# A change to a kernel

A Trainium2 kernel in raw Bass. Each change is traced through the code before it is run; then its result is given, and at the end why.

## The inputs

From the reference program:

~~~python
kernel_name = 'mk_gps_d1_gnn_r8_930cc9'
~~~

The reference program's inputs, by name, type and shape:

~~~text
x: float32 [1250, 512]
src: int32 [41250]
dst: int32 [41250]
edge_weight: float32 [41250]
L0_gnn_W: float32 [512, 512]
L0_gnn_alpha: float32 []
L0_mix_W_qkv: float32 [512, 1536]
L0_mix_random_matrix: float32 [64, 32]
L0_mix_W_out: float32 [512, 512]
L0_mix_b_out: float32 [512]
L0_ffn_gate_w: float32 [8, 512]
L0_ffn_gate_b: float32 [8]
L0_ffn_w1: float32 [8, 512, 2048]
L0_ffn_b1: float32 [8, 2048]
L0_ffn_w2: float32 [8, 2048, 512]
L0_ffn_b2: float32 [8, 512]
~~~

## The kernel

This version passes the check below. Parts that the changes do not touch are left out, as marked.

~~~python
from contextlib import ExitStack
import concourse.bass as bass
from concourse import mybir
ALU = mybir.AluOpType
ACT = mybir.ActivationFunctionType
AX_X = mybir.AxisListType.X
F32 = mybir.dt.float32
F32R = mybir.dt.float32r
BF16 = mybir.dt.bfloat16
I32 = mybir.dt.int32
U32 = mybir.dt.uint32
P = 128
class Chain:
    def __init__(self, eng, sem):
        self.eng, self.sem, self.n = eng, sem, 0
    def __call__(self, ins):
        ins.then_inc(self.sem, 1)
        self.n += 1
        self.eng.wait_ge(self.sem, self.n)
class Region:
    def __init__(self, nc, start):
        self.nc, self.at = nc, -(-start // 32) * 32
    def __call__(self, name, shape, dt=F32):
        t = self.nc.alloc_sbuf_tensor_at(name, shape, dt, offset=self.at)
        size = mybir.dt.size(dt)
        for n in shape[1:]:
            size *= n
        self.at += -(-size // 32) * 32
        assert self.at <= self.nc.sbuf_usable_end, (name, self.at, self.nc.sbuf_usable_end)
        return t
def ds(start, size):
    return bass.ds(start, size)
def gps_layer(nc, x, src, dst, edge_weight, gnn_W, gnn_alpha, W_qkv, R_feat, W_out, b_out,
              gate_w, gate_b, w1, b1, w2, b2, out):
    N, D = x.shape
    E = src.shape[0]
    HD, FD = R_feat.shape
    NH = D // HD
    NE, _, HID = w1.shape
    TOPK = 2
    CAP = int(1.2 * N / NE)
    EPS = 1e-5
    TP = 125
    T = N // TP
    KD = D // P
    NF = NH * FD
    assert T * TP == N and TOPK == 2
    GC, WIN = 5, 26
    GE = GC * P
    FULL = E // GE
    TAIL = E - FULL * GE
    KEYS = T * WIN
    RING = 2
    PSR = 3
    GPI = 6
    TURNS = -(-E // (GE * GPI))
    G = TURNS * GPI
    assert GPI % RING == 0 and GPI % PSR == 0 and TURNS == T + 1 and 0 < TAIL and FULL < G
    NWIN = -(-N // WIN)
    AW = max(NWIN * WIN, N + WIN)
    SLOTS = 188
    SB = 96
    BLOCKS = (slice(0, SB), slice(SB, SLOTS))
    ROWS = 2 * SB
    TRASH = NE * ROWS
    HT = HID // P
    CH = 4
    NCH = HT // CH
    NP = 2 * NCH
    WR = 4
    LEAD = WR - 1
    assert SLOTS >= CAP and CH == KD and WR == NCH
    xg_rows = nc.dram_tensor("xg_rows", (TRASH + TOPK * N, D), F32, kind="Internal").ap()
    y_rows = nc.dram_tensor("y_rows", (NE * ROWS, D), F32, kind="Internal").ap()
    ctx = ExitStack()
    with ctx:
        def sem(name):
            return ctx.enter_context(nc.semaphore(name))
        bank = [ctx.enter_context(nc.psum_tensor(f"bank{i}", [P, 512], F32)) for i in range(8)]
        keep = Region(nc, nc.sbuf_base)
        X = keep("X", [TP, T + 1, D])
# ... lines 82 to 95 left out
        zero_c = keep("zero_c", [P, 1])
        lg = keep("lg", [TP, T, NE])
        eps_c = keep("eps_c", [TP, 1])
        scat_idx = keep("scat_idx", [TP, TOPK * T], U32)
# ... lines 100 to 102 left out
        A = graph("A", [TP, T, AW])
# ... lines 104 to 117 left out
        KV = graph("KV", [P, 2, 260])
        shared = graph.at
        H_hi = graph("H_hi", [TP, T, D], F32R)
        QT = graph("QT", [P, 2, N])
        Wo_hi = Region(nc, graph.at)("Wo_hi", [P, KD, D], F32R)
        xnT = graph("xnT", [P, KD, TP])
        V = graph("V", [TP, D])
# ... lines 125 to 130 left out
        wcat_at = graph.at
# ... lines 132 to 169 left out
        zero_rows = first("zero_rows", [SB, D])
# ... lines 171 to 181 left out
        moe = Region(nc, keep.at)
        raw = moe("raw", [P, WR, CH, 512])
        parts = moe("parts", [P, WR, 2, CH, 512], F32R)
        over_ = moe.at
        shp = [TP, T, NE]
        flat = [TP, T * NE]
# ... lines 188 to 191 left out
        cmp_gt = moe("cmp_gt", [TP, T * NE, NE])
        cmp_eq = moe("cmp_eq", [TP, T * NE, NE])
        lower_e = moe("lower_e", [TP, NE, NE])
        rank = moe("rank", flat)
        earlier = moe("earlier", flat)
        is_k = moe("is_k", [TP, TOPK, T * NE])
        routed = moe("routed", flat)
        wm = moe("wm", flat)
# ... lines 200 to 210 left out
        room = moe("room", [TP, 2, NE])
        fits = moe("fits", [TP, 2, T * NE])
        sel = moe("sel", flat, BF16)
        first_row = moe("first_row", flat)
        slot = moe("slot", [TP, 2, T * NE])
        p_sel = moe("p_sel", flat)
        trash = moe("trash", [TP, TOPK * T])
# ... lines 218 to 222 left out
        rows2 = Region(nc, wcat_at)
        xn2 = rows2("xn2", [TP, T, D])
        em = Region(nc, over_)
        xg = em("xg", [SB, 2, D])
        xgT = em("xgT", [P, KD, 2 * SLOTS], F32R)
        yT = em("yT", [P, KD, SLOTS])
        y_cross = em("y_cross", [P, KD, SLOTS])
        y = em("y", [SB, 2, D])
        hid = em("hid", [P, HT, 2 * SLOTS], F32R)
        pre = em("pre", [P, 4, SLOTS])
        gel = em("gel", [P, 4, SLOTS])
        got_low = em("got_low", [TP, T, D])
        cm = Region(nc, keep.at)
        got = cm("got", [TP, T, D])
        res = cm("res", [TP, T, D])
        assert cm.at <= over_
# ... lines 239 to 242 left out
        xg_zeroed = sem("xg_zeroed")
# ... lines 244 to 262 left out
        route_consts = sem("route_consts"); route_step = sem("route_step"); exp_ready = sem("exp_ready")
        over_ready = sem("over_ready"); over_out = sem("over_out"); srch_step = sem("srch_step")
        mask_ready = sem("mask_ready"); rank_out = sem("rank_out"); idx_ready = sem("idx_ready")
        gath_ready = sem("gath_ready"); scattered = sem("scattered")
        raw_in = [sem(f"raw_in{i}") for i in range(WR)]
        w_hi_ready = sem("w_hi_ready"); w_lo_ready = sem("w_lo_ready"); w_end_hi = sem("w_end_hi"); w_end_ready = sem("w_end_ready"); piece_out = sem("piece_out")
        xg_in = sem("xg_in"); xgT_out = sem("xgT_out"); x_hi_ready = sem("x_hi_ready"); x_lo_ready = sem("x_lo_ready")
# ... lines 270 to 276 left out
        EDGE_STEPS, EXP_AT, GEN_STEPS, SRCH, ROUNDS, ROUNDS_TURN = 8, 2, 8, 8, 15, 5
        S_QKT, S_EDGE = 0, 2 * KD
        S_MAP = S_EDGE + 7
        S_GT = S_MAP + 4
        S_SMALL = S_GT + KD
        N_SETUP = S_SMALL + 1
        block = ctx.enter_context(nc.Block())
        def bc(ap, shape):
            return ap.to_broadcast(shape)
        def row3(t):
            return t[:, :].rearrange("g (c p) -> g c p", c=GC)
        @block.sync
        def _(sp):
            sp.wait_ge(rows_zeroed, 1)
            for row, vec in ((row_src, src), (row_dst, dst), (row_w, edge_weight)):
                sp.dma_start(row[0:FULL, :], vec[0:FULL * GE].rearrange("(g e) -> g e", e=GE)).then_inc(edges_in, 16)
                sp.dma_start(row[FULL:FULL + 1, 0:TAIL], vec[FULL * GE:E].rearrange("(a e) -> a e", a=1)).then_inc(edges_in, 16)
            sp.dma_start(raw_qk[:], W_qkv[:, 0:2 * D].rearrange("(k p) n -> p k n", p=P)).then_inc(qk_in, 16)
            sp.wait_ge(consts_made, 1)
            for j in range(2):
                sp.dma_start(Rbd[j * HD:(j + 1) * HD, j * FD:(j + 1) * FD], R_feat).then_inc(r_in, 16)
            for p in (slice(0, 112), slice(112, TP)):
                sp.dma_start(X[p, 0:T, :], x.rearrange("(t p) d -> p t d", p=TP)[p]).then_inc(x_in, 16)
            sp.dma_start(raw_g[:], gnn_W.rearrange("(k p) n -> p k n", p=P)).then_inc(g_in, 16)
            sp.dma_start(Wcat[:, :, D:2 * D], W_qkv[:, 2 * D:3 * D].rearrange("(k p) n -> p k n", p=P)).then_inc(v_in, 16)
            sp.dma_start(Wo[:], W_out.rearrange("(k p) n -> p k n", p=P)).then_inc(wo_in, 16)
            sp.dma_start(bo_all[:], b_out.partition_broadcast(TP)).then_inc(bo_in, 16)
            sp.dma_start(xg_rows[0:TRASH, :].rearrange("(b p) d -> p b d", p=SB),
                         bc(zero_rows[:, :].unsqueeze(1), [SB, TRASH // SB, D])).then_inc(xg_zeroed, 16)
            sp.wait_ge(x2_ready, T)
            def load_piece(e, c):
                if c < NCH:
                    part = w1[ds(e, 1), :, c * 512:(c + 1) * 512].rearrange("e (k p) h -> p (e k) h", p=P)
                else:
                    part = w2[ds(e, 1), (c - NCH) * 512:(c - NCH + 1) * 512, :].rearrange("e (j p) d -> p (e j) d", p=P)
                sp.dma_start(raw[:, c % WR], part).then_inc(raw_in[c % WR], 16)
            def load_xg(e):
                sp.dma_start(xg[:], xg_rows[ds(e * ROWS, ROWS), :].rearrange("(c p) d -> p c d", p=SB)).then_inc(xg_in, 16)
            def store_y(e):
                sp.wait_ge(y_ready, 2 * e + 4)
                sp.dma_start(y_rows[ds(e * ROWS, ROWS), :].rearrange("(c p) d -> p c d", p=SB), y[:]).then_inc(y_stored, 16)
            def expert(e, first, last_one):
                if not last_one:
                    sp.wait_ge(xgT_out, e * 2 + 2)
                    load_xg(e + 1)
                for c in range(NP):
                    ahead = c + LEAD + WR
                    if not last_one or ahead < NP:
                        sp.wait_ge(w_lo_ready, e * NP + (c + LEAD + 1))
                        sp.wait_ge(w_end_ready, e * NP + (c + LEAD + 1))
                        load_piece(e + ahead // NP, ahead % NP)
                    if c == 1 and not first:
                        store_y(e - 1)
            for c in range(WR):
                load_piece(0, c)
            sp.wait_ge(scattered, 16 * TOPK * T)
            sp.wait_ge(xg_zeroed, 16)
            sp.wait_ge(gath_ready, 1)
            load_xg(0)
            for c in range(LEAD):
                sp.wait_ge(w_lo_ready, c + 1)
                sp.wait_ge(w_end_ready, c + 1)
                load_piece(0, WR + c)
            expert(0, True, False)
            with sp.Fori(1, NE - 1) as e:
                expert(e, False, False)
            expert(NE - 1, False, True)
            store_y(NE - 1)
            for t in range(T):
                sp.wait_ge(res_ready, t + 1)
                sp.dma_start(out[t * TP:(t + 1) * TP, :], res[:, t, :]).then_inc(stored, 16)
            sp.wait_ge(stored, 16 * T)
        @block.gpsimd
        def _(pool):
# ... lines 351 to 358 left out
            g.memset(Rbd[:], 0.0).then_inc(consts_made, 1)
            pool.wait_ge(consts_made, 1)
            g.affine_select(out=ident[:], in_=ident[:], compare_op=ALU.not_equal, fill=1.0, base=0,
                            pattern=[[-1, P]], channel_multiplier=1).then_inc(ident_made, 1)
            g.affine_select(out=valid[:], in_=valid[:], compare_op=ALU.is_gt, fill=0.0, base=E,
                            pattern=[[-1, GE]], channel_multiplier=-GE).then_inc(consts_made, 1)
            g.iota(iota_r[:], [[1, P]], base=0, channel_multiplier=0, allow_small_or_imprecise_dtypes=True)
            g.iota(iota_k[:], [[1, KEYS]], base=0, channel_multiplier=0, allow_small_or_imprecise_dtypes=True)
# ... lines 367 to 373 left out
            g.memset(tri_b[:], 1.0).then_inc(consts_made, 1)
            pool.wait_ge(consts_made, 3)
            g.affine_select(out=tri_b[:], in_=tri_b[:], compare_op=ALU.is_gt, fill=0.0, base=0,
                            pattern=[[1, TP]], channel_multiplier=-1).then_inc(consts_made, 1)
            g.memset(A[:], 0.0).then_inc(A_step, 1)
            def distances(gi, s):
                g.tensor_tensor(away[:, s], bc(iota_k[:, :].unsqueeze(1), [P, GC, KEYS]),
                                bc(col_key[:, ds(gi, 1), :].rearrange("p a c -> p (a c)").unsqueeze(2), [P, GC, KEYS]),
                                ALU.subtract).then_inc(away_ready, 1)
            pool.wait_ge(act_setup, S_MAP)
            for s in range(RING):
                distances(s, s)
            with pool.Fori(1, G // RING) as n:
                for s in range(RING):
                    pool.wait_ge(key_ready, n * RING + (s + 1 - RING))
                    distances(n * RING + s, s)
            pool.wait_ge(x2_ready, T)
            g.memset(lower_e[:], 1.0).then_inc(route_consts, 1)
            pool.wait_ge(route_consts, 1)
            g.affine_select(out=lower_e[:], in_=lower_e[:], compare_op=ALU.is_gt, fill=0.0, base=0,
                            pattern=[[1, NE], [-1, NE]], channel_multiplier=0).then_inc(route_consts, 1)
            g.iota(first_row[:], [[0, T], [ROWS, NE]], base=0, channel_multiplier=0, allow_small_or_imprecise_dtypes=True)
            g.iota(trash[:], [[N, TOPK], [TP, T]], base=TRASH, channel_multiplier=1,
                   allow_small_or_imprecise_dtypes=True).then_inc(route_consts, 1)
            pool.wait_ge(idx_ready, 1)
            pool.wait_ge(xn2_kept, T)
            pool.wait_ge(xg_zeroed, 16)
            for t in range(T):
                for k in range(TOPK):
                    g.indirect_dma_start(out=xg_rows, out_offset=bass.IndirectOffsetOnAxis(ap=scat_idx[:, k * T + t:k * T + t + 1], axis=0),
                                         in_=xn2[:, t, :], in_offset=None).then_inc(scattered, 16)
            with pool.Fori(0, NE * NP // WR) as n:
                for c in range(WR):
                    pool.wait_ge(w_hi_ready, (n * WR + c) * (CH - 1) + 1)
                    g.tensor_tensor(parts[:, c, 0, CH - 1, :], raw[:, c, CH - 1, :], bc(zero_c[:, 0:1], [P, 512]), ALU.add).then_inc(w_end_hi, 1)
                    pool.wait_ge(w_hi_ready, (n * WR + c) * (CH - 1) + (CH - 1))
                    g.tensor_tensor(parts[:, c, 1, CH - 2, :], raw[:, c, CH - 2, :], parts[:, c, 0, CH - 2, :].bitcast(F32), ALU.subtract)
                    pool.wait_ge(w_end_hi, n * WR + (c + 1))
                    g.tensor_tensor(parts[:, c, 1, CH - 1, :], raw[:, c, CH - 1, :], parts[:, c, 0, CH - 1, :].bitcast(F32),
                                    ALU.subtract).then_inc(w_end_ready, 1)
            pool.wait_ge(gath_ready, 1)
            def gather(to, k, t, rows):
                return g.indirect_dma_start(out=to, out_offset=None, in_=rows,
                                            in_offset=bass.IndirectOffsetOnAxis(ap=gath_idx[:, k * T + t:k * T + t + 1], axis=0))
            pool.wait_ge(y_stored, 16 * NE)
            for t in range(T):
                gather(got_low[:, t, :], 0, t, y_rows[0:(NE - 1) * ROWS, :]).then_inc(got_low_in[2 * t // T], 16)
            pool.wait_ge(y_stored, 16 * (NE + 1))
            for t in range(T):
                gather(got[:, t, :], 1, t, y_rows).then_inc(got_in[t], 16)
        @block.tensor
        def _(pe):
            mm, tr = nc.tensor.matmul, nc.tensor.transpose
            def begin(k):
                if k >= 8:
                    pe.wait_ge(act_setup, k - 7)
                return bank[k % 8]
# ... lines 431 to 473 left out
            PT, PA, PB, PKV, PKS = bank[3], bank[4], bank[5], bank[6], bank[7]
            def products(ps, slot):
                for j in range(GC):
                    for part in range(2):
                        last = mm(ps[:, 0:KEYS], src_w[:, slot, j, part * P:(part + 1) * P], key1h[:, slot, j, :],
                                  start=(j == 0 and part == 0), stop=(j == GC - 1 and part == 1))
                return last
            def group(gi, s):
                pe.wait_ge(src_ready, gi + 1)
                pe.wait_ge(key_ready, gi + 1)
                products(bank[s % PSR], s % RING).then_inc(grp_out, 1)
            def tile_work(i, first):
                G_ = lambda s: group(i * GPI + s, s)
# ... lines 487 to 492 left out
                def project(ps, cols, ks):
                    for k in ks:
                        last = mm(ps, xnT[:, k, :], Wcat[:, k, cols], start=(k == 0), stop=(k == KD - 1))
                    return last
# ... lines 497 to 534 left out
            PZ, PN, PG, PM, PX, PL = bank[4], bank[5], bank[0], bank[1], bank[2], bank[7]
            SPLIT = ((0, 0), (0, 1), (1, 0))
            def gate(t):
                for k in range(KD):
                    last = mm(PL[0:TP, 0:NE], xn2T[:, k, :], gwT[:, k, :], start=(k == 0), stop=(k == KD - 1))
                last.then_inc(gate_out, 1)
            def turn_xn2(t):
                pe.wait_ge(xn2_ready, t + 1)
                for k in range(KD):
                    last = tr(PX[:, k * TP:(k + 1) * TP], xn2_t[:, k * P:(k + 1) * P], ident[0:TP, 0:TP])
                last.then_inc(xn2T_out, 1)
# ... lines 546 to 591 left out
            def ranks(ps, mask):
                mm(ps[0:TP, 0:T * NE], tri_b[:], mask[:], start=True, stop=False, skip_group_check=True)
                for s in range(1, T):
                    last = mm(ps[0:TP, s * NE:T * NE], ones_b[:], mask[:, 0:(T - s) * NE], start=False,
                              stop=(s == T - 1), skip_group_check=True)
                last.then_inc(rank_out, 1)
# ... lines 598 to 602 left out
            PH, PX, PO = (bank[0], bank[1], bank[4]), (bank[2], bank[3]), (*bank[5:8], bank[4])
            WIDE = max(SLOTS, 256)
            def turn_in(e):
                pe.wait_ge(xg_in, (e + 1) * 16)
                for h in range(2):
                    for k in range(2):
                        for c in range(2):
                            n = BLOCKS[c].stop - BLOCKS[c].start
                            o = k * SLOTS + c * SB
                            last = tr(PX[h][:, o:o + n], xg[0:n, c, (2 * h + k) * P:(2 * h + k + 1) * P], ident[0:n, 0:n])
                    last.then_inc(xgT_out, 1)
            def turn_out(e):
                pe.wait_ge(yT_ready, e + 1)
                for c in range(2):
                    for d in range(KD):
                        last = tr(PX[c][0:BLOCKS[c].stop - BLOCKS[c].start, d * P:(d + 1) * P], yT[:, d, BLOCKS[c]], ident[:])
                    last.then_inc(y_out, 1)
            def split_product(ps, slot, row, col, moving, start, stop):
                cols = slice(col * P, (col + 1) * P)
                mm(ps[:, 0:2 * SLOTS], parts[:, slot, 0, row, cols], moving, start=start, stop=False, skip_group_check=True)
                return mm(ps[:, 0:WIDE], parts[:, slot, 1, row, cols], moving[:, 0:WIDE], start=False, stop=stop,
                          skip_group_check=True)
            def expert(e, first, last_one):
                for c in range(NP):
                    pe.wait_ge(w_lo_ready, e * NP + (c + 1))
                    pe.wait_ge(w_end_ready, e * NP + (c + 1))
                    if c == 0:
                        pe.wait_ge(x_hi_ready, e * 2 + 2)
                        pe.wait_ge(x_lo_ready, e * 2 + 2)
                    if c == NP - 1 and not last_one:
                        pe.wait_ge(y_ready, e * 2 + 2)
                        turn_in(e + 1)
                    for j in range(CH):
                        if c < NCH:
                            q = CH * c + j
                            pe.wait_ge(pre_ready, e * HT + (q + 1))
                            if q == 2 and not first:
                                pe.wait_ge(yT_ready, e)
                            for k in range(KD):
                                last = split_product(PH[q % 3], c % WR, k, j, xgT[:, k, :], k == 0, k == KD - 1)
                            last.then_inc(hid_out, 1)
                        else:
                            q = CH * (c - NCH) + j
                            if q % 2 == 0:
                                pe.wait_ge(hid_lo_ready, e * (HT // 2) + (q // 2 + 1))
                            for d in range(KD):
                                if q == 0 and d == KD - 1:
                                    pe.wait_ge(pre_ready, e * HT + (HT + 2))
                                last = split_product(PO[d], c % WR, j, d, hid[:, q, :], q == 0, q == HT - 1)
                    if c >= NCH:
                        last.then_inc(piece_out, 1)
                    if c == 0 and not first:
                        turn_out(e - 1)
# ... lines 656 to 662 left out
        def _(act):
# ... lines 664 to 669 left out
            def take(k):
                act.wait_ge(pe_setup, k + 1)
                return bank[k % 8]
            def square(gi, s):
                act.wait_ge(away_ready, gi + 1)
                av(away[:, s % RING], away[:, s % RING], ACT.Square).then_inc(square_ready, 1)
            def one_hot(gi, s, free=None):
                act.wait_ge(square_ready, gi + 1)
                if free is not None:
                    act.wait_ge(grp_out, free)
                av(key1h[:, s % RING], away[:, s % RING], ACT.Relu, bias=1.0, scale=-1.0).then_inc(key_ready, 1)
# ... lines 681 to 709 left out
            PT, PA, PB, PKV, PKS = bank[3], bank[4], bank[5], bank[6], bank[7]
            def ahead(i, s, last_turn=False):
                gi = i * GPI
                if not last_turn or s + 1 < GPI:
                    one_hot(gi + (s + 1), s + 1, gi + (s + 1))
                if not last_turn or s + 2 < GPI:
                    square(gi + (s + 2), s + 2)
# ... lines 717 to 742 left out
            PG, PX = bank[0], bank[2]
# ... lines 744 to 747 left out
            def at_hi(t, half):
                tiles = slice(half * T // 2, (half + 1) * T // 2)
                av(At[:, 0, tiles, :], A[:, tiles, ds(t * TP, TP)], ACT.Copy).then_inc(at_hi_ready, 1)
            def std2(t):
                act.wait_ge(x2_ready, t + 1)
                av(sd2[:], stats[:, 1, 1:2], ACT.Sqrt, bias=eps_c[:]).then_inc(std2_done, 1)
            def take_xn2(t):
                act.wait_ge(xn2_ready, t + 1)
                av(xn2[:, ds(t, 1), :].rearrange("p a d -> p (a d)"), xn2_t[:], ACT.Copy).then_inc(xn2_kept, 1)
                act.wait_ge(xn2T_out, t + 1)
                av(xn2T[:], PX[:, 0:KD * TP].rearrange("p (k t) -> p k t", k=KD), ACT.Copy).then_inc(xn2T_ready, 1)
# ... lines 759 to 788 left out
            PH, PX, PO = (bank[0], bank[1], bank[4]), (bank[2], bank[3]), (*bank[5:8], bank[4])
            def split_hi(e, c, j):
                if j == CH - 1:
                    return
                if j == 0:
                    act.wait_ge(raw_in[c % WR], (e * (NP // WR) + (c // WR + 1)) * 16)
                    if c < NCH:
                        act.wait_ge(piece_out, e * NCH + (c + 1))
                    else:
                        act.wait_ge(hid_out, e * HT + CH * (c - NCH + 1))
                av(parts[:, c % WR, 0, j, :], raw[:, c % WR, j, :], ACT.Copy).then_inc(w_hi_ready, 1)
            def x_hi(e):
                for h in range(2):
                    act.wait_ge(xgT_out, e * 2 + (h + 1))
                    av(xgT[:, 2 * h:2 * h + 2, 0:SLOTS], PX[h][:, 0:2 * SLOTS].rearrange("p (k c) -> p k c", k=2), ACT.Copy).then_inc(x_hi_ready, 1)
            def cross_y(e):
                act.wait_ge(piece_out, e * NCH + 2 * NCH)
                for d in range(KD):
                    av(y_cross[:, d, :], PO[d][:, SLOTS:2 * SLOTS], ACT.Identity, bias=b2T[:, ds(e * KD + d, 1)]).then_inc(y_cross_ready, 1)
            def take_y(e):
                act.wait_ge(y_out, e * 2 + 1)
                act.wait_ge(y_stored, (e + 1) * 16)
                av(y[:, 0, :], PX[0][0:SB, :], ACT.Copy).then_inc(y_ready, 1)
            def expert(e, first, last_one):
                if not first:
                    cross_y(e - 1)
                for c in range(NP):
                    for j in range(CH):
                        q = CH * c + j
                        if not last_one or c + LEAD < NP:
                            split_hi(e + (c + LEAD) // NP, (c + LEAD) % NP, j)
                        if c < NCH and j % 2 == 1:
                            two = slice(q % 4 - 1, q % 4 + 1)
                            for b in (q - 1, q):
                                act.wait_ge(pre_ready, e * HT + (b + 4))
                                gelu = av(gel[:, b % 4, :], pre[:, b % 4, :], ACT.Gelu, bias=b1T[:, ds(e * HT + b, 1)])
                            gelu.then_inc(gelu_done, 1)
                            act.wait_ge(gelu_done, e * (HT // 2) + (q // 2 + 1))
                            av(hid[:, q - 1:q + 1, 0:SLOTS], gel[:, two, :], ACT.Copy).then_inc(hid_hi_ready, 1)
                    if c == 1 and not first:
                        take_y(e - 1)
                    if c == NP - 1 and not last_one:
                        x_hi(e + 1)
# ... lines 832 to 835 left out
            for c in range(LEAD):
                for j in range(CH):
                    split_hi(0, c, j)
            x_hi(0)
            expert(0, True, False)
            with act.Fori(1, NE - 1) as e:
                expert(e, False, False)
# ... lines 843 to 846 left out
        def _(dve):
# ... lines 848 to 878 left out
            PT, PA, PB = bank[3], bank[4], bank[5]
            def wait_apart(sem, value):
                dve.wait_ge(sem, value)
                dve.sem_inc(waited_apart, 1)
            def sources(gi, slot):
                for j in range(GC):
                    last = v.scalar_tensor_tensor(
                        out=src_w[:, slot, j, :].rearrange("p (a k) -> p a k", a=2),
                        in0=bc(iota_r[:, :].unsqueeze(1), [P, 2, P]),
                        scalar=col_r[:, ds(gi, 1), j],
                        in1=bc(col_w[:, ds(gi, 1), j, :].rearrange("p a w -> p (a w)").unsqueeze(2), [P, 2, P]),
                        op0=ALU.is_equal, op1=ALU.mult)
                return last
            def add_group(gi, s):
                at = dve.value_load(first_dst[0:1, ds(gi, 1)], min_val=0, max_val=N - 1)
                dve.wait_ge(grp_out, gi + 2)
                dve.wait_ge(A_step, gi + 1)
                win = A[:, :, ds(at, WIN)]
                v.tensor_tensor(win, win, bank[s % PSR][0:TP, 0:KEYS].rearrange("p (b w) -> p b w", b=T), ALU.add).then_inc(A_step, 1)
            dve.wait_ge(act_setup, S_MAP)
            dve.wait_ge(edge_step, EDGE_STEPS)
            def norm_tile(i):
                v.tensor_scalar(xn[:], X[:, ds(i, 1), :].rearrange("p a d -> p (a d)"), mv[:, ds(i, 1), 0], rstd[:, ds(i, 1)],
                                ALU.subtract, ALU.mult).then_inc(xn_ready, 1)
# ... lines 903 to 947 left out
                        def link(ins):
                            k[0] += 1
                            ins.then_inc(gen_step, 1)
                            dve.wait_ge(gen_step, n * GEN_STEPS + k[0])
# ... lines 952 to 968 left out
            PZ, PN, PM, PL = bank[4], bank[5], bank[1], bank[7]
# ... lines 970 to 972 left out
            def at_lo(t, half):
                dve.wait_ge(at_hi_ready, t * 2 + (half + 1))
                tiles = slice(half * T // 2, (half + 1) * T // 2)
                v.tensor_tensor(At[:, 1, tiles, :], A[:, tiles, ds(t * TP, TP)], At[:, 0, tiles, :].bitcast(F32),
                                ALU.subtract).then_inc(at_lo_ready, 1)
            def norm2(t):
                dve.wait_ge(std2_done, t + 1)
                v.reciprocal(rstd2[:], sd2[:]).then_inc(rstd2_ready, 1)
                dve.wait_ge(rstd2_ready, t + 1)
                v.tensor_scalar(xn2_t[:], X[:, ds(t, 1), :].rearrange("p a d -> p (a d)"), stats[:, 1, 0:1], rstd2[:],
                                ALU.subtract, ALU.mult).then_inc(xn2_ready, 1)
            def logits(t):
                dve.wait_ge(gate_out, t + 1)
                v.tensor_tensor(lg[:, ds(t, 1), :].rearrange("p a e -> p (a e)"), PL[0:TP, 0:NE], gate_b_all[:], ALU.add).then_inc(lg_ready, 1)
# ... lines 987 to 1026 left out
            st = Chain(dve, route_step)
            def tv(ap):
                return ap.rearrange("p (t e) -> p t e", e=NE)
            dve.wait_ge(lg_ready, T)
# ... lines 1031 to 1044 left out
            st(v.tensor_tensor(c4(cmp_eq), c4(cmp_eq), bc(lower_e[:, :, :].unsqueeze(1), [TP, T, NE, NE]), ALU.mult))
            st(v.tensor_tensor(cmp_gt[:], cmp_gt[:], cmp_eq[:], ALU.add))
            st(v.tensor_reduce(rank[:], cmp_gt[:], AX_X, ALU.add))
            v.tensor_scalar(is_k[:, 0, :], rank[:], 0.0, None, ALU.is_equal)
            v.tensor_scalar(is_k[:, 1, :], rank[:], 1.0, None, ALU.is_equal)
            st(v.tensor_scalar(routed[:], rank[:], float(TOPK), None, ALU.is_lt))
            st(v.tensor_tensor(wm[:], routed[:], prf, ALU.mult))
            st(v.scalar_tensor_tensor(out=wm[:], in0=routed[:], scalar=-1.0, in1=wm[:], op0=ALU.add, op1=ALU.add))
            v.memset(thr[:], 0)
# ... lines 1054 to 1059 left out
            with dve.Fori(0, ROUNDS // ROUNDS_TURN) as n:
                for r in range(ROUNDS_TURN):
                    k = [0]
                    def link(ins, wait=True):
                        k[0] += 1
                        ins.then_inc(srch_step, 1)
                        if wait:
                            dve.wait_ge(srch_step, n * (SRCH * ROUNDS_TURN) + (SRCH * r + k[0]))
                    v.tensor_tensor(over[:, :, :].rearrange("p j (t e) -> p j t e", e=NE), bc(tv(wm[:, :]).unsqueeze(1), [TP, 3, T, NE]),
                                    bc(cand[:, :, :].bitcast(F32).unsqueeze(2), [TP, 3, T, NE]), ALU.is_ge).then_inc(over_ready, 1)
                    link(v.tensor_tensor(thr[:], thr[:], more[:], ALU.bitwise_or), wait=False)
                    link(v.tensor_scalar(bits[:], bits[:], 2, None, ALU.logical_shift_right))
                    link(v.tensor_scalar(next_bits[:], bits[:], 2, None, ALU.logical_shift_right))
                    link(v.tensor_tensor(next_cand[:], next_bits[:], bc(thr[:, :].unsqueeze(1), [TP, 3, NE]), ALU.bitwise_or), wait=False)
                    dve.wait_ge(over_out, n * ROUNDS_TURN + (r + 1))
                    link(v.tensor_reduce(n_over[:], bank[0][0:TP, 0:3 * T * NE].rearrange("p (j t e) -> p j e t", j=3, t=T), AX_X, ALU.add))
# ... lines 1076 to 1081 left out
            thr_b = bc(thr[:, :].bitcast(F32).unsqueeze(1), shp)
            v.tensor_tensor(tv(above[:, :]), tv(wm[:, :]), thr_b, ALU.is_gt).then_inc(mask_ready, 1)
            v.tensor_tensor(tv(tied[:, :]), tv(wm[:, :]), thr_b, ALU.is_equal).then_inc(mask_ready, 1)
            dve.wait_ge(rank_out, 1)
            st(v.tensor_reduce(room[:, 0, :], bank[1][0:TP, 0:T * NE].rearrange("p (t e) -> p e t", t=T), AX_X, ALU.add))
# ... lines 1087 to 1089 left out
            st(v.tensor_tensor(fits[:, 1, :], fits[:, 0, :], tied[:], ALU.mult))
            v.tensor_tensor(sel[:], fits[:, 1, :], above[:], ALU.add).then_inc(mask_ready, 1)
            dve.wait_ge(mask_ready, 3)
            dve.wait_ge(rank_out, 3)
            st(v.tensor_tensor(slot[:, 0, :], bank[3][0:TP, 0:T * NE], first_row[:], ALU.add))
            st(v.tensor_tensor(slot[:, 1, :], slot[:, 0, :], sel[:], ALU.mult))
            kf = [TP, TOPK, T * NE]
            v.tensor_tensor(pick[:, 0], is_k[:], bc(slot[:, 1:2, :], kf), ALU.mult)
            st(v.tensor_tensor(pick[:, 1], is_k[:], bc(sel[:, :].unsqueeze(1), kf), ALU.mult))
            pk = lambda i: pick[:, i].rearrange("p k (t e) -> p (k t) e", e=NE)
            v.tensor_reduce(slot_k[:], pk(0), AX_X, ALU.add)
# ... lines 1101 to 1103 left out
            st(v.tensor_tensor(scat_f[:, 1, :], scat_f[:, 0, :], slot_k[:], ALU.add))
            v.tensor_copy(scat_idx[:], scat_f[:, 1, :]).then_inc(idx_ready, 1)
            PH, PX, PO = (bank[0], bank[1], bank[4]), (bank[2], bank[3]), (*bank[5:8], bank[4])
            def split_lo(e, c, j):
                if j < CH - 2:
                    dve.wait_ge(w_hi_ready, (e * NP + c) * (CH - 1) + (j + 1))
                    low = v.tensor_tensor(parts[:, c % WR, 1, j, :], raw[:, c % WR, j, :], parts[:, c % WR, 0, j, :].bitcast(F32), ALU.subtract)
                    if j == CH - 3:
                        low.then_inc(w_lo_ready, 1)
            def x_lo(e):
                for h in range(2):
                    dve.wait_ge(x_hi_ready, e * 2 + (h + 1))
                    k = slice(2 * h, 2 * h + 2)
                    v.tensor_tensor(xgT[:, k, SLOTS:], PX[h][:, 0:2 * SLOTS].rearrange("p (k c) -> p k c", k=2),
                                    xgT[:, k, 0:SLOTS].bitcast(F32), ALU.subtract).then_inc(x_lo_ready, 1)
            def hid_lo(e, q):
                dve.wait_ge(hid_hi_ready, e * (HT // 2) + (q // 2 + 1))
                v.tensor_tensor(hid[:, q:q + 2, SLOTS:], gel[:, q % 4:q % 4 + 2, :], hid[:, q:q + 2, 0:SLOTS].bitcast(F32),
                                ALU.subtract).then_inc(hid_lo_ready, 1)
            def add_y(e):
                dve.wait_ge(piece_out, e * NCH + 2 * NCH)
                for d in range(KD):
                    dve.wait_ge(y_cross_ready, e * KD + (d + 1))
                    last = v.tensor_tensor(yT[:, d, :], PO[d][:, 0:SLOTS], y_cross[:, d, :], ALU.add)
                last.then_inc(yT_ready, 1)
            def take_y(e):
                dve.wait_ge(y_out, e * 2 + 2)
                dve.wait_ge(y_stored, (e + 1) * 16)
                v.tensor_copy(y[0:SLOTS - SB, 1, :], PX[1][0:SLOTS - SB, :]).then_inc(y_ready, 1)
            def expert(e, first, last_one):
                if not first:
                    add_y(e - 1)
                for c in range(NP):
                    for j in range(CH):
                        q = CH * c + j
                        if c < NCH:
                            dve.wait_ge(hid_out, e * HT + (q + 1))
                            v.tensor_reduce(pre[:, q % 4, :], PH[q % 3][:, 0:2 * SLOTS].rearrange("p (a s) -> p s a", a=2),
                                            AX_X, ALU.add).then_inc(pre_ready, 1)
                        if c < NCH and j == 3:
                            hid_lo(e, q - 3)
                        if 0 < c <= NCH and j == 0:
                            hid_lo(e, q - 2)
                        if j > 0 and (not last_one or c + LEAD < NP):
                            split_lo(e + (c + LEAD) // NP, (c + LEAD) % NP, j - 1)
                    if c == 1 and not first:
                        take_y(e - 1)
                    if c == NP - 1 and not last_one:
                        x_lo(e + 1)
            for c in range(LEAD):
                for j in range(CH):
                    split_lo(0, c, j)
            v.tensor_tensor(p_sel[:], prf, sel[:], ALU.mult)
            st(v.tensor_tensor(c4(cmp_gt), bc(tv(routed[:, :]).unsqueeze(2), [TP, T, NE, NE]),
                               bc(lower_e[:, :, :].unsqueeze(1), [TP, T, NE, NE]), ALU.mult))
            st(v.tensor_reduce(earlier[:], cmp_gt[:], AX_X, ALU.add))
            for k in range(TOPK):
                last = v.scalar_tensor_tensor(out=is_k[:, k, :], in0=earlier[:], scalar=float(k), in1=routed[:],
                                              op0=ALU.is_equal, op1=ALU.mult)
            st(last)
            v.tensor_tensor(pick[:, 0], is_k[:], bc(slot[:, 1:2, :], kf), ALU.mult)
            st(v.tensor_tensor(pick[:, 2], is_k[:], bc(p_sel[:, :].unsqueeze(1), kf), ALU.mult))
            v.tensor_reduce(comb_w[:], pk(2), AX_X, ALU.add)
            st(v.tensor_reduce(slot_k[:], pk(0), AX_X, ALU.add))
            v.tensor_copy(gath_idx[:], slot_k[:]).then_inc(gath_ready, 1)
            x_lo(0)
            v.memset(y[:], 0.0)
# ... lines 1171 to 1174 left out
            def add_low(half):
                dve.wait_ge(got_low_in[half], 16 * T // 2)
                for t in range(half * T // 2, (half + 1) * T // 2):
                    last = v.scalar_tensor_tensor(out=X[:, t, :], in0=got_low[:, t, :], scalar=comb_w[:, t:t + 1], in1=X[:, t, :],
                                                  op0=ALU.mult, op1=ALU.add)
                last.then_inc(part_ready, 1)
# ... lines 1181 to 1189 left out
_INS = ['x', 'src', 'dst', 'edge_weight', 'L0_gnn_W', 'L0_gnn_alpha', 'L0_mix_W_qkv', 'L0_mix_random_matrix',
        'L0_mix_W_out', 'L0_mix_b_out', 'L0_ffn_gate_w', 'L0_ffn_gate_b', 'L0_ffn_w1', 'L0_ffn_b1', 'L0_ffn_w2',
        'L0_ffn_b2']
_OUTS = [((1250, 512), 'float32')]
def kernel(**inputs):
# ... lines 1195 to 1200 left out
    for name in _INS:
# ... lines 1202 to 1205 left out
        args.append(nc.dram_tensor(f"in_{name}_dram", a.shape, _mybir.dt.from_np(a.dtype), kind="ExternalInput").ap())
    for i, (shape, dtype) in enumerate(_OUTS):
        dt = _mybir.dt.from_np(_np.dtype(dtype))
        args.append(nc.dram_tensor(f"out_{i}_dram", shape, dt, kind="ExternalOutput").ap())
# ... lines 1210 to 1214 left out
~~~

## The check

Each version is built for the chip and then run in the instruction-level simulator with its race detector on. The run must end, and the outputs must be finite and agree with the reference within bounds. A version can fail by a data race, a semaphore race, a deadlock, NaN or inf, wrong values, a read of memory that it has not written, or a refusal by the build. The simulator fills memory that was never written with NaN and refuses most reads of bytes that still belong to an earlier tile. The race detector takes semaphore waits and drains, with what follows from them, as order. Queue order serves between TensorE's matmuls and transposes, except in the row-tile case below; on another engine it does not order a compute instruction's write after an earlier compute instruction's read, whatever the distance. It also counts as data races, when nothing orders them, two engines on one PSUM bank and 32-partition quadrant, reads included; two matmuls from different row tiles of one tiling mode into one bank and quadrant; and two Pool instructions in which different Q7 cores both read or both write the same 16 partitions, the cores being counted from each operand's start partition. A wait on an engine's compute instruction covers its earlier compute instructions. Most reads of SBUF or PSUM bytes last written under another tensor's name are refused, padding included.

## Change 1, to the kernel above

~~~diff
--- before.py
+++ after.py
@@ -62,7 +62,7 @@
     SB = 96
     BLOCKS = (slice(0, SB), slice(SB, SLOTS))
     ROWS = 2 * SB
-    TRASH = NE * ROWS
+    TRASH = TOPK * N
     HT = HID // P
     CH = 4
     NCH = HT // CH
@@ -70,7 +70,7 @@
     WR = 4
     LEAD = WR - 1
     assert SLOTS >= CAP and CH == KD and WR == NCH
-    xg_rows = nc.dram_tensor("xg_rows", (TRASH + TOPK * N, D), F32, kind="Internal").ap()
+    xg_rows = nc.dram_tensor("xg_rows", (TRASH + NE * ROWS, D), F32, kind="Internal").ap()
     y_rows = nc.dram_tensor("y_rows", (NE * ROWS, D), F32, kind="Internal").ap()
     ctx = ExitStack()
     with ctx:
@@ -193,7 +193,8 @@
         cmp_eq = moe("cmp_eq", [TP, T * NE, NE])
         lower_e = moe("lower_e", [TP, NE, NE])
         rank = moe("rank", flat)
-        earlier = moe("earlier", flat)
+        counts = moe("counts", [TP, 3, T, 4 + NE])
+        earlier = moe("earlier", shp)
         is_k = moe("is_k", [TP, TOPK, T * NE])
         routed = moe("routed", flat)
         wm = moe("wm", flat)
@@ -211,7 +212,7 @@
         room = moe("room", [TP, 2, NE])
         fits = moe("fits", [TP, 2, T * NE])
         sel = moe("sel", flat, BF16)
-        first_row = moe("first_row", flat)
+        first_row = moe("first_row", [TP, 2, T * NE])
         slot = moe("slot", [TP, 2, T * NE])
         p_sel = moe("p_sel", flat)
         trash = moe("trash", [TP, TOPK * T])
@@ -223,7 +224,6 @@
         rows2 = Region(nc, wcat_at)
         xn2 = rows2("xn2", [TP, T, D])
         em = Region(nc, over_)
-        xg = em("xg", [SB, 2, D])
         xgT = em("xgT", [P, KD, 2 * SLOTS], F32R)
         yT = em("yT", [P, KD, SLOTS])
         y_cross = em("y_cross", [P, KD, SLOTS])
@@ -232,6 +232,7 @@
         pre = em("pre", [P, 4, SLOTS])
         gel = em("gel", [P, 4, SLOTS])
         got_low = em("got_low", [TP, T, D])
+        xg = em("xg", [SB, 2, D])
         cm = Region(nc, keep.at)
         got = cm("got", [TP, T, D])
         res = cm("res", [TP, T, D])
@@ -263,7 +264,8 @@
         route_consts = sem("route_consts"); route_step = sem("route_step"); exp_ready = sem("exp_ready")
         over_ready = sem("over_ready"); over_out = sem("over_out"); srch_step = sem("srch_step")
         mask_ready = sem("mask_ready"); rank_out = sem("rank_out"); idx_ready = sem("idx_ready")
-        gath_ready = sem("gath_ready"); scattered = sem("scattered")
+        pads_zeroed = sem("pads_zeroed"); routed_ready = sem("routed_ready"); count_step = sem("count_step"); is_k_ready = sem("is_k_ready")
+        gath_ready = sem("gath_ready"); scattered_low = sem("scattered_low"); scattered_high = sem("scattered_high")
         raw_in = [sem(f"raw_in{i}") for i in range(WR)]
         w_hi_ready = sem("w_hi_ready"); w_lo_ready = sem("w_lo_ready"); w_end_hi = sem("w_end_hi"); w_end_ready = sem("w_end_ready"); piece_out = sem("piece_out")
         xg_in = sem("xg_in"); xgT_out = sem("xgT_out"); x_hi_ready = sem("x_hi_ready"); x_lo_ready = sem("x_lo_ready")
@@ -301,8 +303,8 @@
             sp.dma_start(Wcat[:, :, D:2 * D], W_qkv[:, 2 * D:3 * D].rearrange("(k p) n -> p k n", p=P)).then_inc(v_in, 16)
             sp.dma_start(Wo[:], W_out.rearrange("(k p) n -> p k n", p=P)).then_inc(wo_in, 16)
             sp.dma_start(bo_all[:], b_out.partition_broadcast(TP)).then_inc(bo_in, 16)
-            sp.dma_start(xg_rows[0:TRASH, :].rearrange("(b p) d -> p b d", p=SB),
-                         bc(zero_rows[:, :].unsqueeze(1), [SB, TRASH // SB, D])).then_inc(xg_zeroed, 16)
+            sp.dma_start(xg_rows[TRASH:, :].rearrange("(b p) d -> p b d", p=SB),
+                         bc(zero_rows[:, :].unsqueeze(1), [SB, NE * ROWS // SB, D])).then_inc(xg_zeroed, 16)
             sp.wait_ge(x2_ready, T)
             def load_piece(e, c):
                 if c < NCH:
@@ -311,7 +313,7 @@
                     part = w2[ds(e, 1), (c - NCH) * 512:(c - NCH + 1) * 512, :].rearrange("e (j p) d -> p (e j) d", p=P)
                 sp.dma_start(raw[:, c % WR], part).then_inc(raw_in[c % WR], 16)
             def load_xg(e):
-                sp.dma_start(xg[:], xg_rows[ds(e * ROWS, ROWS), :].rearrange("(c p) d -> p c d", p=SB)).then_inc(xg_in, 16)
+                sp.dma_start(xg[:], xg_rows[ds(e * -ROWS + (TRASH + (NE - 1) * ROWS), ROWS), :].rearrange("(c p) d -> p c d", p=SB)).then_inc(xg_in, 16)
             def store_y(e):
                 sp.wait_ge(y_ready, 2 * e + 4)
                 sp.dma_start(y_rows[ds(e * ROWS, ROWS), :].rearrange("(c p) d -> p c d", p=SB), y[:]).then_inc(y_stored, 16)
@@ -329,14 +331,17 @@
                         store_y(e - 1)
             for c in range(WR):
                 load_piece(0, c)
-            sp.wait_ge(scattered, 16 * TOPK * T)
-            sp.wait_ge(xg_zeroed, 16)
-            sp.wait_ge(gath_ready, 1)
-            load_xg(0)
-            for c in range(LEAD):
+            def load_next(c):
                 sp.wait_ge(w_lo_ready, c + 1)
                 sp.wait_ge(w_end_ready, c + 1)
                 load_piece(0, WR + c)
+            load_next(0)
+            sp.wait_ge(xg_zeroed, 16)
+            sp.wait_ge(scattered_low, 16 * T)
+            load_xg(0)
+            for c in range(1, LEAD):
+                load_next(c)
+            sp.wait_ge(scattered_high, 16 * T)
             expert(0, True, False)
             with sp.Fori(1, NE - 1) as e:
                 expert(e, False, False)
@@ -392,25 +397,45 @@
             pool.wait_ge(route_consts, 1)
             g.affine_select(out=lower_e[:], in_=lower_e[:], compare_op=ALU.is_gt, fill=0.0, base=0,
                             pattern=[[1, NE], [-1, NE]], channel_multiplier=0).then_inc(route_consts, 1)
-            g.iota(first_row[:], [[0, T], [ROWS, NE]], base=0, channel_multiplier=0, allow_small_or_imprecise_dtypes=True)
-            g.iota(trash[:], [[N, TOPK], [TP, T]], base=TRASH, channel_multiplier=1,
+            g.iota(first_row[:, 0, :], [[0, T], [-ROWS, NE]], base=TRASH + (NE - 1) * ROWS, channel_multiplier=0,
+                   allow_small_or_imprecise_dtypes=True)
+            g.iota(first_row[:, 1, :], [[0, T], [ROWS, NE]], base=0, channel_multiplier=0, allow_small_or_imprecise_dtypes=True)
+            g.iota(trash[:], [[N, TOPK], [TP, T]], base=0, channel_multiplier=1,
                    allow_small_or_imprecise_dtypes=True).then_inc(route_consts, 1)
+            g.memset(counts[:], 0.0).then_inc(pads_zeroed, 1)
+            pool.wait_ge(pads_zeroed, 1)
+            pool.wait_ge(routed_ready, 1)
+            rt = routed[:, :].rearrange("p (t e) -> p t e", e=NE)
+            zeros = bc(zero_c[0:TP, :].unsqueeze(2), shp)
+            st = Chain(pool, count_step)
+            st(g.tensor_tensor(counts[:, 0, :, 4:], rt, zeros, ALU.add))
+            st(g.tensor_tensor(counts[:, 1, :, 4:], counts[:, 0, :, 4:], counts[:, 0, :, 3:3 + NE], ALU.add))
+            st(g.tensor_tensor(counts[:, 2, :, 4:], counts[:, 1, :, 4:], counts[:, 1, :, 2:2 + NE], ALU.add))
+            st(g.tensor_tensor(earlier[:], counts[:, 2, :, 4:], counts[:, 2, :, 0:NE], ALU.add))
+            st(g.tensor_tensor(earlier[:], earlier[:], rt, ALU.subtract))
+            k3 = lambda k: is_k[:, k, :].rearrange("p (t e) -> p t e", e=NE)
+            st(g.tensor_tensor(k3(1), earlier[:], rt, ALU.mult))
+            g.tensor_tensor(k3(0), rt, k3(1), ALU.subtract).then_inc(is_k_ready, 1)
             pool.wait_ge(idx_ready, 1)
             pool.wait_ge(xn2_kept, T)
             pool.wait_ge(xg_zeroed, 16)
-            for t in range(T):
-                for k in range(TOPK):
-                    g.indirect_dma_start(out=xg_rows, out_offset=bass.IndirectOffsetOnAxis(ap=scat_idx[:, k * T + t:k * T + t + 1], axis=0),
-                                         in_=xn2[:, t, :], in_offset=None).then_inc(scattered, 16)
-            with pool.Fori(0, NE * NP // WR) as n:
+            for k, done in enumerate((scattered_low, scattered_high)):
+                rows = xg_rows if k == 0 else xg_rows[0:TRASH + (NE - 1) * ROWS, :]
+                for t in range(T):
+                    g.indirect_dma_start(out=rows, out_offset=bass.IndirectOffsetOnAxis(ap=scat_idx[:, k * T + t:k * T + t + 1], axis=0),
+                                         in_=xn2[:, t, :], in_offset=None).then_inc(done, 16)
+            def split_end(n, c):
+                pool.wait_ge(w_hi_ready, (n * WR + c) * (CH - 1) + 1)
+                g.tensor_tensor(parts[:, c, 0, CH - 1, :], raw[:, c, CH - 1, :], bc(zero_c[:, 0:1], [P, 512]), ALU.add).then_inc(w_end_hi, 1)
+                pool.wait_ge(w_hi_ready, (n * WR + c) * (CH - 1) + (CH - 1))
+                g.tensor_tensor(parts[:, c, 1, CH - 2, :], raw[:, c, CH - 2, :], parts[:, c, 0, CH - 2, :].bitcast(F32), ALU.subtract)
+                pool.wait_ge(w_end_hi, n * WR + (c + 1))
+                g.tensor_tensor(parts[:, c, 1, CH - 1, :], raw[:, c, CH - 1, :], parts[:, c, 0, CH - 1, :].bitcast(F32),
+                                ALU.subtract).then_inc(w_end_ready, 1)
+            split_end(0, LEAD)
+            with pool.Fori(1, NE * NP // WR) as n:
                 for c in range(WR):
-                    pool.wait_ge(w_hi_ready, (n * WR + c) * (CH - 1) + 1)
-                    g.tensor_tensor(parts[:, c, 0, CH - 1, :], raw[:, c, CH - 1, :], bc(zero_c[:, 0:1], [P, 512]), ALU.add).then_inc(w_end_hi, 1)
-                    pool.wait_ge(w_hi_ready, (n * WR + c) * (CH - 1) + (CH - 1))
-                    g.tensor_tensor(parts[:, c, 1, CH - 2, :], raw[:, c, CH - 2, :], parts[:, c, 0, CH - 2, :].bitcast(F32), ALU.subtract)
-                    pool.wait_ge(w_end_hi, n * WR + (c + 1))
-                    g.tensor_tensor(parts[:, c, 1, CH - 1, :], raw[:, c, CH - 1, :], parts[:, c, 0, CH - 1, :].bitcast(F32),
-                                    ALU.subtract).then_inc(w_end_ready, 1)
+                    split_end(n, c)
             pool.wait_ge(gath_ready, 1)
             def gather(to, k, t, rows):
                 return g.indirect_dma_start(out=to, out_offset=None, in_=rows,
@@ -836,6 +861,8 @@
             for c in range(LEAD):
                 for j in range(CH):
                     split_hi(0, c, j)
+                av(parts[:, c, 0, CH - 1, :], raw[:, c, CH - 1, :], ACT.Copy).then_inc(w_end_hi, 1)
+            act.wait_ge(gath_ready, 1)
             x_hi(0)
             expert(0, True, False)
             with act.Fori(1, NE - 1) as e:
@@ -1045,9 +1072,8 @@
             st(v.tensor_tensor(c4(cmp_eq), c4(cmp_eq), bc(lower_e[:, :, :].unsqueeze(1), [TP, T, NE, NE]), ALU.mult))
             st(v.tensor_tensor(cmp_gt[:], cmp_gt[:], cmp_eq[:], ALU.add))
             st(v.tensor_reduce(rank[:], cmp_gt[:], AX_X, ALU.add))
-            v.tensor_scalar(is_k[:, 0, :], rank[:], 0.0, None, ALU.is_equal)
-            v.tensor_scalar(is_k[:, 1, :], rank[:], 1.0, None, ALU.is_equal)
-            st(v.tensor_scalar(routed[:], rank[:], float(TOPK), None, ALU.is_lt))
+            v.tensor_scalar(routed[:], rank[:], float(TOPK), None, ALU.is_lt).then_inc(routed_ready, 1)
+            dve.wait_ge(routed_ready, 1)
             st(v.tensor_tensor(wm[:], routed[:], prf, ALU.mult))
             st(v.scalar_tensor_tensor(out=wm[:], in0=routed[:], scalar=-1.0, in1=wm[:], op0=ALU.add, op1=ALU.add))
             v.memset(thr[:], 0)
@@ -1091,9 +1117,10 @@
             v.tensor_tensor(sel[:], fits[:, 1, :], above[:], ALU.add).then_inc(mask_ready, 1)
             dve.wait_ge(mask_ready, 3)
             dve.wait_ge(rank_out, 3)
-            st(v.tensor_tensor(slot[:, 0, :], bank[3][0:TP, 0:T * NE], first_row[:], ALU.add))
+            st(v.tensor_tensor(slot[:, 0, :], bank[3][0:TP, 0:T * NE], first_row[:, 0, :], ALU.add))
             st(v.tensor_tensor(slot[:, 1, :], slot[:, 0, :], sel[:], ALU.mult))
             kf = [TP, TOPK, T * NE]
+            dve.wait_ge(is_k_ready, 1)
             v.tensor_tensor(pick[:, 0], is_k[:], bc(slot[:, 1:2, :], kf), ALU.mult)
             st(v.tensor_tensor(pick[:, 1], is_k[:], bc(sel[:, :].unsqueeze(1), kf), ALU.mult))
             pk = lambda i: pick[:, i].rearrange("p k (t e) -> p (k t) e", e=NE)
@@ -1153,14 +1180,13 @@
             for c in range(LEAD):
                 for j in range(CH):
                     split_lo(0, c, j)
+                for j in (CH - 2, CH - 1):
+                    dve.wait_ge(*((w_hi_ready, (c + 1) * (CH - 1)) if j == CH - 2 else (w_end_hi, c + 1)))
+                    low = v.tensor_tensor(parts[:, c, 1, j, :], raw[:, c, j, :], parts[:, c, 0, j, :].bitcast(F32), ALU.subtract)
+                low.then_inc(w_end_ready, 1)
             v.tensor_tensor(p_sel[:], prf, sel[:], ALU.mult)
-            st(v.tensor_tensor(c4(cmp_gt), bc(tv(routed[:, :]).unsqueeze(2), [TP, T, NE, NE]),
-                               bc(lower_e[:, :, :].unsqueeze(1), [TP, T, NE, NE]), ALU.mult))
-            st(v.tensor_reduce(earlier[:], cmp_gt[:], AX_X, ALU.add))
-            for k in range(TOPK):
-                last = v.scalar_tensor_tensor(out=is_k[:, k, :], in0=earlier[:], scalar=float(k), in1=routed[:],
-                                              op0=ALU.is_equal, op1=ALU.mult)
-            st(last)
+            st(v.tensor_tensor(slot[:, 0, :], bank[3][0:TP, 0:T * NE], first_row[:, 1, :], ALU.add))
+            st(v.tensor_tensor(slot[:, 1, :], slot[:, 0, :], sel[:], ALU.mult))
             v.tensor_tensor(pick[:, 0], is_k[:], bc(slot[:, 1:2, :], kf), ALU.mult)
             st(v.tensor_tensor(pick[:, 2], is_k[:], bc(p_sel[:, :].unsqueeze(1), kf), ALU.mult))
             v.tensor_reduce(comb_w[:], pk(2), AX_X, ALU.add)
~~~

### Trace

1. Hunks in order.
   - `TRASH = TOPK * N`, and `xg_rows` becomes `(TRASH + NE * ROWS, D)`: trash rows first, expert rows after.
   - New `counts`; `earlier` takes shape `shp`; `first_row` gets two planes.
   - `xg` moves from the start of `em` to its end.
   - Semaphores `pads_zeroed`, `routed_ready`, `count_step`, `is_k_ready`, `scattered_low`, `scattered_high` arrive; `scattered` goes.
   - SP zeroes `xg_rows[TRASH:]`, and `load_xg` uses a reversed expert offset. Its first call loses `sp.wait_ge(gath_ready, 1)` and, of the scatters, waits only on the low ones.
   - Pool computes `is_k` by shifted sums, scatters low then high, and `split_end` starts at piece 3.
   - ACT does the last row's high part for pieces 0..2, then waits on `gath_ready`.
   - DVE drops the rank-based `is_k`, computes the low parts of rows 2 and 3 for pieces 0..2, and reads `bank[3]` a second time for `first_row[:, 1, :]`.

2. Row numbers. `N` is 1250, so `TRASH` is 2500, and `ROWS` is 192. Expert e sits at 2500 + (NE-1-e)*192, in both `first_row[:, 0, :]` and `load_xg`. Trash values run 0..2499. The zero fill covers NE*192 rows in NE*2 blocks of 96. For e+1 = NE-1 the load offset is 2500, still inside. The numbering agrees.

3. Are the high scatters clear of expert 0, which SP loads early? Expert 0 occupies the last 192 rows. The high scatters take `xg_rows[0:TRASH + (NE - 1) * ROWS, :]`, which stops before it. With k = 1 meaning the higher-numbered expert, that choice is never expert 0. `sp.wait_ge(scattered_low, 16 * T)` covers the other ten writes. This is sound if `is_k` is right.

4. Pool prefix sums. `counts` has 4 zero pads, then NE columns. Slices `3:3+NE`, `2:2+NE` and `0:NE` shift by 1, 2 and 4, which gives an inclusive sum for up to 8 experts. The pads of all three planes come from the memset, closed by `pool.wait_ge(pads_zeroed, 1)`. Subtracting `rt` makes it exclusive. Two experts are routed per token, so `earlier * rt` is 1 only at the second, and `rt - k3(1)` marks the first. `Chain` waits between Pool steps, and DVE waits for `is_k_ready` before `pick`. More than 8 experts would break the sum, but nothing printed suggests that.

5. `routed` is written by DVE with `routed_ready`, and Pool waits for 1 before reading it. DVE waits for it too before `wm`. All Pool operands are SBUF, which suits that engine.

6. Semaphores with two writers. ACT gives `w_end_hi` 1..3 for pieces 0..2. Pool's `split_end(0, 3)` waits for `w_hi_ready` 3*3+1 = 10, and ACT issues that tenth increment after its third `w_end_hi`. Pool then waits for 4. For `w_end_ready`, DVE gives 1..3. Pool's fourth follows `w_hi_ready` 10, which follows ACT's `gath_ready` wait, which follows DVE's third. Both counts are ordered.

7. Is there a wait cycle? ACT does pieces 0..2 and waits for `gath_ready`. DVE needs only `w_hi_ready` up to 9 and `w_end_hi` up to 3 to get there. Pool's scatters need `idx_ready`, given before DVE's split work. SP's `load_next(0)` needs `w_lo_ready` 1 and `w_end_ready` 1, both from DVE. No cycle shows in these lines.

8. Raw slot reuse. `load_next(0)` overwrites `raw[:, 0]` after DVE's `w_end_ready` 1. DVE waited for ACT's `w_end_hi` 1 before it, so ACT's four copies and DVE's four subtractions are complete.

9. Removed wait. SP formerly waited for `gath_ready` before `load_xg(0)`. It protected `xg` bytes shared with routing buffers, and everything downstream of `xg_in`. Bytes first: the parts of `em` ahead of the new `xg` sum to 6016+3008+3008+4096+24064+3008+3008+20480 = 66688, so `xg` begins 66688 bytes after `over_`, and the end of `em` is unchanged. The printed routing buffers are a few KiB each or less. Whether `xn2` at `wcat_at`, still being read by the high scatters, reaches that far depends on omitted lines; it stays open. `xgT` does overlap the routing start, and ACT's `act.wait_ge(gath_ready, 1)` before `x_hi(0)` protects it from ACT's write.

10. What does PE do once `xg_in` reaches 16? `turn_in(0)` runs `pe.wait_ge(xg_in, (e + 1) * 16)` and transposes into `PX[h]`, where `PX = (bank[2], bank[3])`. With h = 1 it writes `bank[3]`, columns 0..375, on all 128 partitions.

11. Who still reads `bank[3]`? DVE, on the added line `st(v.tensor_tensor(slot[:, 0, :], bank[3][0:TP, 0:T * NE], first_row[:, 1, :], ALU.add))`. It stands after the three-piece split loop and before `gath_ready`. In the version before, the last printed rank read of `bank[3]` preceded `idx_ready`, hence the scatters, hence `xg_in`.

12. Is the new read ordered before the transposes? `xg_in` 16 depends on `load_next(0)` (DVE's `w_end_ready` 1, end of piece 0), `xg_zeroed`, and `scattered_low` 160 (DVE's `idx_ready`). After `w_end_ready` 1, DVE still has pieces 1 and 2, `p_sel`, and then the `bank[3]` read. None of that is among SP's conditions, since `load_next(1)` and `load_next(2)` come after `load_xg(0)`. ACT's `gath_ready` wait holds back `x_hi(0)` and what follows it on ACT, not PE's `turn_in(0)`; PE does not need `x_hi_ready` until its `expert`, after `turn_in(0)`.

13. Could an unseen PE line close it? The call of `turn_in(0)` is in omitted lines 656 to 662, which this diff leaves alone. That span must hold the first `turn_in`, three `expert` calls, a `Fori` header, the last `turn_out` and the next block's decorator: seven lines already. A `gath_ready` wait there had no former use, because `xg_in` implied it. The printed `turn_in` has none.

14. The reverse order is unguarded too: if PE writes first, DVE adds `first_row` to transposed activations and gets bad gather indices. The Trainium skill's PSUM page says that engines touching one bank and 32-partition quadrant together collide, and that access must be guarded by semaphore per bank and quadrant. PE and DVE here share bank 3 in all quadrants DVE reads.

15. Weighing. The `bank[3]` pair has no ordering path on any schedule, so the detector should report it whichever side runs first. Wrong indices would be a consequence. Lesser doubts are the negative multiplier in `ds(e * -ROWS + ...)` and the unseen overlap of `xg` with `xn2`; neither is shown to fail. The forecast is a data race between PE's `turn_in(0)` and DVE's second read of the ranks.

Verdict before the run: it fails with a data race (chance of passing: 7 in 100).

### Result

The version failed with a data race.

~~~text
PsumBankConflict: PSUM bank conflict (core 0): PE WRITE(bank3) and the earlier DVE READ(bank3) both use PSUM bank 3, partitions 0-31, and nothing orders them: the earlier instruction is DVE instruction #833 and engine PE is only synchronized with DVE instructions through #823.
Prior Instruction I-4490 : DVE TensorTensor out=[dt.float32@slot_168_set:[[160, 125], [1, 80]]] in=[dt.float32@bank3_set:[[512, 125], [1, 80]], dt.float32@first_row_167_set+80:[[160, 125], [1, 80]]] op=AluOpType.add  update:S[route_step]++1
Current Instruction I-1356 :  PE Matmult out=[dt.float32@bank3_set:[[512, 128], [1, 96]]] in=[dt.float32@ident_50_set:[[128, 96], [1, 96]], dt.float32@xg_184_set+256:[[1024, 96], [1, 128]]] start_tensor_calc=True stop_tensor_calc=True is_transpose=True tile_size=(128, 128) tile_position=(0, 0) 
~~~

## Trying a fix

Steps 11 and 12 found it. DVE instruction #833 is the added `first_row[:, 1, :]` read, and PE's write is `turn_in(0)` with h = 1; PE is ordered only through DVE #823. The repair can put that read before `idx_ready`, which the scatters and hence `xg_in` already follow.

~~~diff
--- before.py
+++ after.py
@@ -1121,4 +1121,5 @@
             st(v.tensor_tensor(slot[:, 1, :], slot[:, 0, :], sel[:], ALU.mult))
             kf = [TP, TOPK, T * NE]
+            st(v.tensor_tensor(slot[:, 0, :], bank[3][0:TP, 0:T * NE], first_row[:, 1, :], ALU.add))
             dve.wait_ge(is_k_ready, 1)
             v.tensor_tensor(pick[:, 0], is_k[:], bc(slot[:, 1:2, :], kf), ALU.mult)
@@ -1186,5 +1187,4 @@
                 low.then_inc(w_end_ready, 1)
             v.tensor_tensor(p_sel[:], prf, sel[:], ALU.mult)
-            st(v.tensor_tensor(slot[:, 0, :], bank[3][0:TP, 0:T * NE], first_row[:, 1, :], ALU.add))
             st(v.tensor_tensor(slot[:, 1, :], slot[:, 0, :], sel[:], ALU.mult))
             v.tensor_tensor(pick[:, 0], is_k[:], bc(slot[:, 1:2, :], kf), ALU.mult)
~~~

The moved read precedes `idx_ready`, so the scatters, `xg_in` and PE's transposes follow it. Plane 0 of `slot` is free by then, since the preceding `st` closes its product, and it keeps the sum in SBUF until the gather indices need it. `Chain` counts its own steps, and no tile is added. The main remaining risk is a hidden second fault: the high scatters may still read `xn2` while tiles of `em` are written, which the omitted layout decides. Chance of passing: 76 in 100.

The patched version read memory that it had not written, or went out of bounds.

~~~text
RuntimeError: Attempt to read data for sbuf tensor xn2_175 (id: 132) accessed memory that's potentially conflicting with
  - pre_181 (line 24, 
~~~

### A second try, on top of the first

The first try's PSUM conflict no longer shows; another fault that it hid does. A read of `xn2` meets bytes since written as `pre`; the message is cut after that name. After the scatters start, `xn2` is read only by them. Formerly all 20 preceded `load_xg(0)`; the change makes `xg_in` follow only the low ones. PE and DVE can then reach `pre` while high ones still read. In `em`, `pre` begins at byte 40192 and ends at 43200. An overlapping 20480-byte `xn2` begins after 19712 and ends before 63680, so `xgT`, `y` and `xg` are clear. Only `hid`, `pre`, `gel` and `got_low` can meet it, and their first writes start with DVE's reduction into `pre`. That engine must wait for `scattered_high`; the early load and `xgT` split stay.

~~~diff
--- before.py
+++ after.py
@@ -1195,4 +1195,5 @@
             x_lo(0)
             v.memset(y[:], 0.0)
+            dve.wait_ge(scattered_high, 16 * T)
             expert(0, True, False)
             with dve.Fori(1, NE - 1) as e:
~~~

DVE's first reduction into `pre` now follows all high scatters; ACT's `gel` and `hid` writes follow through `pre_ready`, and `got_low` through the stored results. Ten scatters of 16 make exactly 160. Pool issues them before any wait on expert work, so no cycle arises, and `gath_ready` is already given. The left-out lines after the memset likely hold `pre_ready` credits, which this delays harmlessly. A third fault in the later, not yet simulated part is the remaining risk. Chance of passing: 82 in 100.

The patched version passed the check.

The run shows that the moved read and the added wait suffice in the simulator; the patched version was not run on a chip. No run tested the second hunk alone. The patch cures both faults. It gives up running expert 0's reductions beside the high scatters. The second try guessed that `pre_ready` credits stand after the memset; its own diff shows `expert(0, True, False)` directly after it, so the new wait delays no credit there. The credits stand in lines left out, so that `pre` is written first is inferred: PE waits for `q + 1` and ACT for `b + 4`, which fits three credits, and with three ACT's first `gel` write follows DVE's first reduction. PE could take the wait before its first products, since DVE's reductions follow `hid_out`.

## Why change 1 failed

Two rules decide the case. By the message and the Trainium skill's PSUM page, two engines on one bank and quadrant must be ordered. In the passing kernel the printed rank read stood before `idx_ready`, and SP's `gath_ready` wait guarded the load as well. ACT's new `gath_ready` wait holds back `x_hi(0)`, not PE. A chip would be exposed to `PSUM_COLLISION` and wrong reads, or to ranks overwritten by activations and so bad gather indices (not run).

The second rule is the check's: most reads of SBUF or PSUM bytes last written under another tensor's name are refused. Tiles placed by offset in raw Bass may share bytes, and only the kernel's own waits and drains keep a compute instruction that writes the new tile behind the last reader of the old one. Before the change, SP's single wait on `scattered` did this for every writer of expert 0's `em` tiles, because each followed `xg_in`. Splitting the semaphore left that pipeline behind half of the scatters, and SP's later `scattered_high` wait holds back SP and what its later loads feed, not DVE's first reductions. A chip could then scatter values of `pre` as rows of `xn2` (not run).

The trace in hindsight. The forecast was right about the first fault. Steps 10 to 12 decided it: bank 3 as `PX[1]`, the late second read, and no link from DVE's later work to `xg_in`. Step 13 inferred the contents of left-out PE lines; the message confirms that no sufficient wait stands there. Step 4 left NE open; the message's 80 columns with T = 10 give NE = 8, so shifts of 1, 2 and 4 suffice. The build accepted the negative multiplier in `ds(...)`, and the patched version's outputs agree with the reference.

Step 9 asked whether `xn2`, still read by the high scatters, reaches `xg`. The second message places `xn2` so that it does not. The same question applied to the other `em` buffers, since `xg_in` no longer implied that all the scatters had completed, and was not asked of them. That was the second fault.

To carry over. When a change adds a late read of a PSUM bank, or removes or narrows a wait before a load, follow the load's completion to the next engine that touches that bank and check that the chain passes through every earlier access by another engine to the same bank and quadrant. A wait added on a third engine does not order the writer unless the writer waits for something that follows that wait. When a wait is narrowed, ask of every buffer written downstream whether its bytes are still being read under another name.
